# A change to a kernel

A Trainium2 kernel in raw Bass. Each change is traced through the code before it is run; then its result is given, and at the end why.

## The inputs

From the reference program:

~~~python
kernel_name = 'mk_sandwich_d1_jaxref_r4_25b3a3'
~~~

The reference program's inputs, by name, type and shape:

~~~text
L0_attn_x: float32 [16, 512, 256]
L0_attn_proj_local: float32 [256, 256]
L0_attn_proj_global: float32 [256, 256]
L0_attn_Wl_in: float32 [768, 256]
L0_attn_bl_in: float32 [768]
L0_attn_Wl_out: float32 [256, 256]
L0_attn_bl_out: float32 [256]
L0_attn_Wg_in: float32 [768, 256]
L0_attn_bg_in: float32 [768]
L0_attn_Wg_out: float32 [256, 256]
L0_attn_bg_out: float32 [256]
L0_attn_fusion_w: float32 [2]
L0_attn_ln_gamma: float32 [256]
L0_attn_ln_beta: float32 [256]
L0_ffn_w_router: float32 [256, 32]
L0_ffn_w_gate: float32 [32, 256, 256]
L0_ffn_w_up: float32 [32, 256, 256]
L0_ffn_w_down: float32 [32, 256, 256]
~~~

## The kernel

This version passes the check below. Parts that the changes do not touch are left out, as marked.

~~~python
import concourse.bass as bass
from concourse import mybir
from contextlib import ExitStack
E_PARTS_Q = (0, 0, 0, 1, 1, 2)
E_PARTS_K = (0, 1, 2, 0, 1, 0)
def attention_moe_program(nc, T, x, pT_l, pT_g, winT_l, winT_g, woT_l, woT_g, bqk_l, bqk_g, bv_l, bv_g,
                          bo_l, bo_g, fusion_w, gamma, beta, w_router, w_gate, w_up, w_down, out):
    f32, bf16, u32 = mybir.dt.float32, mybir.dt.bfloat16, mybir.dt.uint32
    ALU, ACT, AX = mybir.AluOpType, mybir.ActivationFunctionType, mybir.AxisListType
    P = 128
    D = 256
    NH, HD = 16, 16
    WIN = 256
    NW = T // WIN
    E = 32
# ... lines 16 to 19 left out
    UNITS = 24
    LU = 8
    GROUPS = 8
    NPART = 6 * HD
    KROWS = NPART + 3
    BROW = KROWS + 1
    CHUNKS = [(r, min(P, CAP - r)) for r in range(0, CAP, P)]
    NCH = len(CHUNKS)
    ROW = D + 4
    MEAN, RSTD, GATE, TOKEN = D, D + 1, D + 2, D + 3
    PIECES = [p_ for p_ in ((0, CAP // P, P), (CAP // P, 1, CAP % P)) if p_[1] * p_[2]]
# ... lines 31 to 33 left out
    def nth(w, per, k=0):
        i, c = w
        n = c * per + k + 1
        return n if i is None else i * (2 * per) + n
    def back(w, n=1):
        return (w[0], w[1] - n)
    def exists(w):
        return w[0] is not None or 0 <= w[1] < NW
    def num(w):
        return w[1] if w[0] is None else w[0] * 2 + w[1]
    def wait(eng, sem, w, per=1, k=0):
        if exists(w):
            eng.wait_ge(sem, nth(w, per, k))
    x_w = x.rearrange("b s f -> (b s) f").rearrange("(w q p) f -> w p q f", q=2, p=P)
# ... lines 48 to 50 left out
    with ExitStack() as ctx:
        def sb(name, shape, dt=f32, on=ctx):
            return on.enter_context(nc.sbuf_tensor(name, shape, dt))
        def sem(name):
            return ctx.enter_context(nc.semaphore(name))
# ... lines 56 to 59 left out
        onesb = sb("onesb", [P, P], bf16)
        iota_e = sb("iota_e", [P, E])
        mhalf = sb("mhalf", [P, 4])
        weff = sb("weff", [P, 2, 2, 3 * D])
        wo = sb("wo", [P, 4, D])
        bqk = sb("bqk", [P, 2, 4])
        bias_row = sb("bias_row", [P, D])
# ... lines 67 to 72 stand in the diff
        ve_e = sb("ve_e", [P, 2, NCH])
        rs_e = sb("rs_e", [P, 2, NCH])
        v_pad = sb("v_pad", [P, 2, 2, 2, NH, 32])
        xw = sb("xw", [P, 2, 2, D])
        xr = sb("xr", [P, 2, 2, D])
        xn = sb("xn", [P, 2, D])
        xnT = sb("xnT", [P, 2, WIN])
# ... lines 80 to 82 left out
        mx = sb("mx", [P, 2, 2, NH])
        mneg = sb("mneg", [P, 2, 2, NH])
        mparts = sb("mparts", [P, 2, 2, 3, NH], bf16)
        mT = sb("mT", [48, 2, WIN], bf16)
        OT = sb("OT", [P, 2, 4, WIN])
        rden = sb("rden", [P, 2, NH])
        On = sb("On", [P, 2, 2, D])
        OnT = sb("OnT", [P, 2, 2, WIN])
        fbuf = sb("fbuf", [P, 2, D])
        ybuf = sb("ybuf", [P, 2, D])
        xrow = sb("xrow", [P, 2, ROW])
        x1 = xrow[:, :, 0:D]
        left = sb("left", [P, 2])
        obuf = sb("obuf", [P, 2, D])
        xn2 = sb("xn2", [P, 2, D])
        xn2T = sb("xn2T", [P, 2, WIN])
# ... lines 99 to 110 left out
        base = sb("base", [P, E])
# ... lines 112 to 119 left out
        with ExitStack() as prep:
            pT = sb("pT", [P, 2, 2, D], on=prep)
            winT = sb("winT", [P, 2, 2, 3 * D], on=prep)
            bv = sb("bv", [P, 4], on=prep)
            bvb = sb("bvb", [P, 4, P], on=prep)
            bo = sb("bo", [P, 2, D], on=prep)
            fus = sb("fus", [P, 2], on=prep)
            fus_e = sb("fus_e", [P, 2], on=prep)
            fus_m = sb("fus_m", [P, 2], on=prep)
        with ExitStack() as attn:
            pt = sb("pt", [P, 8, 512], on=attn)
            stack = sb("stack", [P, 2, 2, 2, 8, 2, WIN], bf16, on=attn)
        with ExitStack() as experts:
            erows = sb("erows", [P, RING, NCH, ROW], on=experts)
            zb = sb("zb", [P, RING, NCH, D], on=experts)
            idx_e = sb("idx_e", [P, RING, NCH], u32, on=experts)
            eT = sb("eT", [P, 2, 2, CAP], on=experts)
            sg = sb("sg", [P, 2, CAP], on=experts)
# ... lines 138 to 145 stand in the diff
        fus_exp = sem("fus_exp")
        wo_ready = sem("wo_ready")
        bias_ps = sem("bias_ps")
        const_pool = sem("const_pool")
        const_dve = sem("const_dve")
        zeroed = sem("zeroed")
        x_in = [sem("x_in0"), sem("x_in1")]
# ... lines 153 to 166 left out
        v_ready = sem("v_ready")
        s1_full = sem("s1_full")
        s1_read = sem("s1_read")
# ... lines 170 to 215 left out
        oe_ready = sem("oe_ready")
        oe_out = [sem(f"oe_out{n}") for n in range(RING)]
        TR_USES = [("x2T", 3, x2T_ready, 1, 0), ("lg", 3, lg_ready, 1, 0), ("n_g0", 2, on_ready[1], 2, 0),
                   ("n_g1", 2, on_ready[1], 2, 1), ("mT_g", 1, mT_ready[1], 1, 0), ("oT_g", 2, onT_ready[1], 1, 0),
                   ("cs", 3, cs_read, 1, 0), ("op", 2, f_ready, 1, 0), ("n_l0", 1, on_ready[0], 2, 0),
                   ("n_l1", 1, on_ready[0], 2, 1), ("mT_l", 0, mT_ready[0], 1, 0), ("oT_l", 1, onT_ready[0], 1, 0)]
        PJ_USES = [("xnT", 0, xnT_ready, 1, 0), ("p0", 0, x32_ready, 4, 0), ("p1", 0, x32_ready, 4, 1),
# ... lines 223 to 234 stand in the diff
            eng.wait_ge(const_pool, 1)
            eng.wait_ge(sem, value)
        def wait_read(eng, uses, name, s, ago):
            at = [u[0] for u in uses].index(name)
            step, left = s, ago
            while left:
                at -= 1
                if at < 0:
                    at, step = len(uses) - 1, back(step)
                    if step[0] is None and step[1] < 0:
                        return
# ... lines 246 to 253 stand in the diff
            with eng.Fori(0, (NW - 6) // 2) as i:
                one((i, 4), 0)
                one((i, 5), 1)
            for s in range(NW - 2, NW + 3):
                one((None, s), s % 2)
        def expert_turns(eng, one, tail=0):
            turns = (E - RING) // RING
# ... lines 261 to 267 left out
        def eexists(e):
            return e[0] is not None or 0 <= e[1] < E
        def eth(e, per=1, k=0):
            i, n = e
            n = n * per + k + 1
            return n if i is None else i * (RING * per) + n
        def ering(e, size, per):
            i, n = e
            n = per * (n // size + 1)
            return n if i is None else i * (RING // size * per) + n
        def enum(e):
            return e[1] if e[0] is None else e[0] * RING + e[1]
        def alternate(w, per):
            i, n = w
            n = per * (n // 2 + 1)
            return n if i is None else i * per + n
        def stages(s):
            return [w if exists(w) else None for w in (s, back(s, 1), back(s, 2), back(s, 3))]
        def q_stack(par, b, h, lo, n, rows=KROWS):
            return stack[0:rows, par, b, 0, h % 8, h // 8, lo:lo + n]
        def k_stack(par, b, h, lo, n, rows=KROWS):
            return stack[0:rows, par, b, 1, h % 8, h // 8, lo:lo + n]
# ... lines 290 to 311 stand in the diff
            def expert_weights(e):
                r, before = e[1] % 3, (e[0], e[1] - 3)
                if eexists(before):
                    wait_alone(sp, gu_full, eth(before, 2, 1))
                for n in range(3):
                    if n == 2 and eexists(before):
                        wait_alone(sp, ye_full, eth(before))
                    sp.dma_start(ew[:, r, n, :, :], w_e[n][bass.ds(enum(e), 1)].rearrange("e p c f -> (e p) c f")
                                 ).then_inc((gu_in, gu_in, down_in)[n][r], 16)
            w_e = [w.rearrange("e (c p) f -> e p c f", p=P) for w in (w_gate, w_up, w_down)]
            def spread_parts(j, a, par):
                b, qk = j // 2, j % 2
                wait_alone(sp, lo_ready, nth(a, 4, j))
                for n, part in enumerate((E_PARTS_Q, E_PARTS_K)[qk]):
                    sp.dma_start(stack[HD * n:HD * n + HD, par, b, qk, :, :, :].rearrange("d h t n -> d h (t n)"),
                                 parts[:, j, part, :]).then_inc(spread[j], 16)
            def maxima_in(b, w, par):
                wait_alone(sp, mT_ready[b], nth(w, 1))
                sp.dma_start(stack[NPART:KROWS, par, b, 0, :, :, :].rearrange("r h t n -> r (h t) n"), mT[:, b, :]
                             ).then_inc(m_in[b], 16)
            def step(s, par):
                a, c, d, f = stages(s)
                ahead = back(s, -2)
                if a and (ahead[0] is not None or ahead[1] < NW):
                    wait_alone(sp, xn_ready, nth(a, 1))
                    sp.dma_start(xw[:, par, :, :], x_w[bass.ds(num(ahead), 1)].rearrange("w p q f -> (w p) q f")
                                 ).then_inc(x_in[par], 16)
                if a:
                    if exists(back(a, 2)):
                        wait_alone(sp, s2_full, nth(back(a, 2), UNITS, UNITS - 1))
# ... lines 342 to 348 left out
                if d:
                    if exists(back(d, 2)):
                        wait_alone(sp, x1_ready, nth(back(d, 2), 1))
                    sp.dma_start(xr[:, par, :, :], x_w[bass.ds(num(d), 1)].rearrange("w p q f -> (w p) q f")
                                 ).then_inc(xr_in[par], 16)
                if f:
                    wait_alone(sp, o_ready, nth(f, 1))
                    sp.dma_start(out_w[bass.ds(num(f), 1)].rearrange("w p q f -> (w p) q f"), obuf[:, :, :]).then_inc(o_out, 16)
                if a:
                    maxima_in(0, a, par)
                if s[0] is None and s[1] < 3:
                    for n in range(s[1], ZDMAS, 3):
                        zero_slots(n)
                if s[0] is None and s[1] == NW - 2:
                    for e in range(3):
                        expert_weights((None, e))
            steps(sp, step)
            sp.wait_ge(pv_full, GROUPS * NW)
            sp.wait_ge(scat, 32 * NW)
            rows_e = slots_d.rearrange("(e r) f -> e r f", e=E)
            def expert(e):
                r, before = e[1] % RING, (e[0], e[1] - RING)
                if eexists(before):
                    wait_alone(sp, oe_ready, eth(before))
                for n, (lo, m) in enumerate(CHUNKS):
                    sp.dma_start(erows[0:m, r, n, :], rows_e[bass.ds(enum(e), 1), lo:lo + m, :].rearrange("e r f -> (e r) f")
                                 ).then_inc(er_in[r], 16)
                if e[0] is not None or e[1] >= 3:
                    expert_weights(e)
            expert_turns(sp, expert)
            sp.wait_ge(o_out, 16 * NW)
            for r in range(RING):
                sp.wait_ge(oe_out[r], 16 * NCH * len(range(r, E, RING)))
        @block.gpsimd
        def _(pool):
# ... lines 384 to 389 left out
            pool.iota(left[:, :], pattern=[[-P, 2]], base=T, channel_multiplier=-1, allow_small_or_imprecise_dtypes=True)
            pool.iota(iota_e[:, :], pattern=[[1, E]], base=0, channel_multiplier=0, allow_small_or_imprecise_dtypes=True)
            pool.drain()
            for m in (ident, identb):
                pool.affine_select(out=m[:, :], in_=m[:, :], compare_op=ALU.not_equal, fill=1.0,
                                   base=0, pattern=[[-1, P]], channel_multiplier=1)
            pool.affine_select(out=tri[:, :], in_=tri[:, :], compare_op=ALU.is_gt, fill=0.0,
# ... lines 397 to 402 stand in the diff
                pool.tensor_tensor(rstd[:, n, :], ve[:, n, :], mhalf[:, 0:2], ALU.pow).then_inc(ln_rstd[n], 1)
            def remainder(j, a):
                wait(pool, hi_ready, a, 4, j)
                if j < 2:
                    wait(pool, mid_ready, back(a), 4, j + 2)
                else:
# ... lines 409 to 415 left out
            def step(s, par):
                a, c, d, f = stages(s)
                nxt = back(s, -1)
                if a:
                    for j in range(4):
                        remainder(j, a)
                        if j == 3 and (nxt[0] is not None or nxt[1] < NW):
# ... lines 423 to 433 left out
                if d:
                    inv_std(1, d)
                    wait(pool, n1_ready, d)
                    pool.tensor_tensor(ybuf[:, :, :], fbuf[:, :, :], gamma_row[:, :].unsqueeze(1).to_broadcast([P, 2, D]), ALU.mult)
                    pool.drain()
                    pool.tensor_tensor(ybuf[:, :, :], ybuf[:, :, :], beta_row[:, :].unsqueeze(1).to_broadcast([P, 2, D]), ALU.add
# ... lines 440 to 444 left out
                    wait(pool, xn2_ready, back(d))
                    pool.wait_ge(xr_in[par], xr_count(d))
                    pool.tensor_tensor(x1[:, :, :], ybuf[:, :, :], xr[:, par, :, :], ALU.add).then_inc(x1_ready, 1)
                    inv_std(3, d)
                    inv_std(4, d)
            def xr_count(d):
# ... lines 451 to 463 stand in the diff
            def expert(e):
                last, old = back(e), back(e, 2)
                if eexists(old):
                    r = old[1] % RING
                    pool.wait_ge(ne_ready, eth(old))
                    for lo, n, m in PIECES:
                        done = pool.tensor_tensor(zb[0:m, r, lo:lo + n, :], zb[0:m, r, lo:lo + n, :],
                                                  erows[0:m, r, lo:lo + n, 0:D], ALU.add)
                    done.then_inc(oe_ready, 1)
                    wait_alone(pool, oe_ready, eth(old))
                    for n, (lo, m) in enumerate(CHUNKS):
                        pool.indirect_dma_start(
                            out=out_t, out_offset=bass.IndirectOffsetOnAxis(ap=idx_e[0:m, r, n:n + 1], axis=0),
                            in_=zb[0:m, r, n, :], in_offset=None, bounds_check=T - 1, oob_is_err=False).then_inc(oe_out[r], 16)
                if eexists(last):
                    pool.wait_ge(ve_ready, eth(last))
                    pool.tensor_tensor(rs_e[:, last[1] % 2, :], ve_e[:, last[1] % 2, :], mhalf[:, 0:NCH], ALU.pow
                                       ).then_inc(rs_ready, 1)
# ... lines 482 to 487 stand in the diff
            for b in range(2):
                for c in range(2):
                    act.wait_ge(w_fold, n + 1)
                    act.activation(weff[:, b, c, 0:512].rearrange("p (x d h) -> p x d h", d=HD, h=8),
                                   banks[2 * (n // 2 % 2)][:, :].rearrange("p (x h d) -> p x d h", d=HD, h=8), ACT.Copy)
                    act.wait_ge(w_fold, n + 2)
                    act.activation(weff[:, b, c, 512:768], banks[2 * (n // 2 % 2) + 1][:, 0:256], ACT.Copy).then_inc(w_fold_out, 1)
                    n += 2
            def exps(u, c):
                wait(act, s2_full, c, UNITS, u)
                if u < 8:
                    wait(act, pv_full, back(c), GROUPS, 6 + u // 4)
                elif u < 16:
# ... lines 501 to 503 left out
                act.activation(pt[:, u % 8, :], S2[u % 2][:, :], ACT.Exp).then_inc(p_ready, 1)
            def values_out(g, c):
                wait(act, pv_full, c, GROUPS, g)
                b = g // 4
                wait(act, nrm_full[b], back(c), 2, 1)
                act.activation(OT[:, b, g % 4, :], PV[:, 0:WIN], ACT.Copy).then_inc(ot_ready, 1)
            def projected(j, a, par):
# ... lines 511 to 517 stand in the diff
                last.then_inc(x32_ready, 1)
            def v_out(q, a, par):
# ... lines 520 to 526 stand in the diff
                if exists(back(a)):
                    act.wait_ge(m_in[b], nth(back(a), 16, 15))
                act.activation(mT[:, b, :], TR[0:48, 0:WIN // 2].bitcast(bf16), ACT.Copy).then_inc(mT_ready[b], 1)
            def onT_out(b, w):
                wait(act, onT_full[b], w)
                wait(act, o_full, back(w))
                act.activation(OnT[:, b, :, :].rearrange("p t n -> p (t n)"), TR[:, :], ACT.Copy).then_inc(onT_ready[b], 1)
            def step(s, par):
                a, c, d, f = stages(s)
                for k in range(UNITS):
                    if c:
                        exps(k, c)
                        if k in GROUP_AT:
                            values_out(GROUP_AT[k], c)
                    if d and k == LAST_GROUP_AT:
                        values_out(GROUPS - 1, d)
# ... lines 543 to 549 stand in the diff
                        act.activation(xn2T[:, :, :].rearrange("p c n -> p (c n)"), TR[:, :], ACT.Copy).then_inc(x2T_ready, 1)
                    for j in range(4):
                        if a and k == AT[f"p{j}"]:
                            projected(j, a, par)
                    if c and k == AT["mT_g"]:
                        maxima_out(1, c)
                    for q in range(2):
                        if a and k == AT[f"v{q}"]:
                            v_out(q, a, par)
                    if d and k == AT["oT_g"]:
                        onT_out(1, d)
                    if f and k == AT["gate"]:
# ... lines 562 to 571 left out
            def transposed(e):
                act.wait_ge(eT_full, eth(e))
                for c in range(2):
                    last = act.activation(eT[:, e[1] % 2, c, :], banks[c][:, 0:CAP], ACT.Copy)
                last.then_inc(eT_ready, 1)
            def expert(e):
                for m in range(2):
# ... lines 579 to 581 left out
                    act.activation(sg[:, m, :], banks[2 + 2 * m][:, 0:CAP], ACT.Silu).then_inc(sg_ready, 1)
# ... lines 583 to 587 left out
        def _(dve):
            dve.memset(zeros[:, :], 0.0)
            dve.memset(base[:, :], 0.0)
            dve.memset(mv_e[:, :, :, :], 0.0)
            dve.memset(v_pad[:, :, :, :, :, :], 0.0)
            dve.drain()
            for p_ in range(2):
                for q in range(2):
# ... lines 596 to 602 stand in the diff
            dve.drain()
            dve.tensor_scalar(fus_m[:, 0:1], fus_m[:, 1:2], -1.0, None, ALU.mult).then_inc(fus_sem, 1)
            dve.wait_ge(fus_exp, 1)
            dve.reduce_sum(fus_m[:, 1:2], fus_e[:, :], AX.X)
            dve.drain()
            dve.reciprocal(fus_m[:, 1:2], fus_m[:, 1:2])
            dve.drain()
            dve.tensor_scalar(fus_e[:, :], fus_e[:, :], fus_m[:, 1:2], None, ALU.mult)
            dve.drain()
            for b in range(2):
                dve.tensor_scalar(wo[:, 2 * b:2 * b + 2, :], wo[:, 2 * b:2 * b + 2, :], fus_e[:, b:b + 1], None, ALU.mult)
                dve.tensor_scalar(bo[:, b, :], bo[:, b, :], fus_e[:, b:b + 1], None, ALU.mult)
            dve.drain()
            dve.tensor_tensor(bias_row[:, :], bo[:, 0, :], bo[:, 1, :], ALU.add).then_inc(wo_ready, 1)
# ... lines 617 to 626 stand in the diff
                    dve.bn_stats(bst[:, n, q, :], src[:, q, :])
                dve.drain()
                for q in range(2):
                    dve.bn_aggr(mv[:, n, q, :], bst[:, n, q, :])
                dve.drain()
                dve.tensor_scalar(ve[:, n, :], mv[:, n, :, 1], EPS, None, ALU.add).then_inc(ln_var[n], 1)
            def norm(n, dst, src, sem, w):
                wait(dve, ln_rstd[n], w)
                for q in range(2):
                    last = dve.tensor_scalar(dst[:, q, :], src[:, q, :], mv[:, n, q, 0:1], rstd[:, n, q:q + 1],
                                             ALU.subtract, ALU.mult)
                last.then_inc(sem, 1)
            def first_stats(w, par):
                dve.wait_ge(x_in[par], alternate(w, 16))
                stats(0, xw[:, par, :, :], w)
            def first_norm(w, par):
                wait(dve, xnT_full, back(w))
                norm(0, xn, xw[:, par, :, :], xn_ready, w)
            def high_part(j, a):
                wait(dve, x32_ready, a, 4, j)
                if exists(back(a)):
                    dve.wait_ge(spread[j], nth(back(a), 96, 95))
                dve.tensor_copy(parts[:, j, 0, :], x32[:, j % 2, :]).then_inc(hi_ready, 1)
            def mid_part(j, a):
                wait(dve, rest_ready, a, 4, j)
                dve.tensor_copy(parts[:, j, 1, :], rest[:, j % 2, :]).then_inc(mid_ready, 1)
            def maximum(u, a):
# ... lines 654 to 664 stand in the diff
                wait(dve, mT_full[b], back(a))
                dve.tensor_scalar(mparts[:, b, :, 0, :], mx[:, b, :, :], -1.0, None, ALU.mult)
                dve.drain()
                dve.scalar_tensor_tensor(mneg[:, b, :, :], mx[:, b, :, :], -1.0, mparts[:, b, :, 0, :], ALU.mult, ALU.subtract)
                dve.drain()
                dve.tensor_copy(mparts[:, b, :, 1, :], mneg[:, b, :, :])
                dve.drain()
                dve.tensor_tensor(mparts[:, b, :, 2, :], mneg[:, b, :, :], mparts[:, b, :, 1, :], ALU.subtract
                                  ).then_inc(mparts_ready[b], 1)
            def normalise(b, q, w):
                wait(dve, nrm_full[b], w, 2, q)
                src = TR[:, :].rearrange("p (h m) -> p h m", m=32)
                dve.reciprocal(rden[:, b, :], src[:, :, HD])
                dve.drain()
                wait(dve, onT_full[b], back(w))
                dve.tensor_tensor(On[:, b, q, :].rearrange("p (h d) -> p h d", d=HD), src[:, :, 0:HD],
                                  rden[:, b, :].unsqueeze(2).to_broadcast([P, NH, HD]), ALU.mult).then_inc(on_ready[b], 1)
            def route_top(d):
                wait(dve, lg_full, d)
                wait(dve, gsum_ready, back(d))
                dve.tensor_copy(lg[:, :, :], TR[:, 0:2 * E].rearrange("p (q e) -> p q e", q=2))
                dve.drain()
                for q in range(2):
                    dve.max(top[:, q, :], lg[:, q, :])
                dve.drain()
# ... lines 690 to 692 left out
                dve.drain()
                dve.tensor_copy(idx_f[:, :], top_i[:, :, 0])
                dve.drain()
# ... lines 696 to 699 left out
            def route_slot(d):
                wait(dve, cs_full, d)
                dve.tensor_tensor(pos[:, :, :], TR[:, 0:2 * E].rearrange("p (q e) -> p q e", q=2),
                                  base[:, :].unsqueeze(1).to_broadcast([P, 2, E]), ALU.add)
                wait(dve, gsum_ready, d)
                dve.reciprocal(gate1[:, :], gsum[:, :])
                dve.drain()
                dve.tensor_tensor(base[:, :], TR[:, 2 * E:3 * E], base[:, :], ALU.add).then_inc(cs_read, 1)
                dve.tensor_tensor(posh[:, :, :], pos[:, :, :], hot[:, :, :], ALU.mult)
                dve.drain()
                dve.reduce_sum(pos1[:, :], posh[:, :, :], AX.X)
                dve.drain()
                dve.tensor_scalar(okf[:, :], pos1[:, :], float(CAP), None, ALU.is_lt)
                dve.scalar_tensor_tensor(slotf[:, :], idx_f[:, :], float(CAP), pos1[:, :], ALU.mult, ALU.add)
                dve.drain()
# ... lines 715 to 717 left out
                dve.drain()
# ... lines 719 to 721 left out
                dve.tensor_scalar(left[:, :], left[:, :], -float(WIN), None, ALU.add)
            def step(s, par):
                a, c, d, f = stages(s)
                nxt = back(s, -1)
                first = a and (nxt[0] is not None or nxt[1] < NW)
                for k in range(UNITS):
# ... lines 728 to 745 left out
                    if first and k == AT["norm0"]:
                        first_stats(nxt, 1 - par)
                    if first and k == AT["norm0"] + 1:
                        first_norm(nxt, 1 - par)
                    if f and k == AT["cs"]:
                        route_slot(f)
                    if a and k == AT["split_l"]:
                        split_maxima(0, a)
                    if a:
                        for u in S1_AT.get(k, ()):
                            maximum(u, a)
                    if d and k == AT["op"]:
                        wait(dve, o_full, d)
                        wait(dve, y_ready, back(d))
                        dve.tensor_tensor(fbuf[:, :, :], TR[:, :].rearrange("p (q f) -> p q f", q=2),
                                          bias_row[:, :].unsqueeze(1).to_broadcast([P, 2, D]), ALU.add).then_inc(f_ready, 1)
                        dve.drain()
# ... lines 763 to 778 left out
                    if d and k == AT["stats_xn2"]:
                        dve.drain()
# ... lines 781 to 784 left out
            def norms(e):
# ... lines 786 to 789 left out
                for lo, n, m in PIECES:
                    dve.tensor_scalar(idx_e[0:m, r, lo:lo + n], erows[0:m, r, lo:lo + n, TOKEN], -1.0, float(T), ALU.mult, ALU.add)
                for n, (lo, m) in enumerate(CHUNKS):
                    last = dve.tensor_scalar(zb[0:m, r, n, :], erows[0:m, r, n, 0:D], erows[0:m, r, n, MEAN:MEAN + 1],
                                             erows[0:m, r, n, RSTD:RSTD + 1], ALU.subtract, ALU.mult)
                last.then_inc(xe_ready, 1)
            def expert(e):
# ... lines 797 to 799 left out
                if eexists(old):
                    r, b = old[1] % RING, old[1] % 2
                    dve.wait_ge(rs_ready, eth(old))
                    for n, (lo, m) in enumerate(CHUNKS):
# ... lines 804 to 806 left out
                if eexists(e):
                    for m in range(2):
                        dve.wait_ge(sg_ready, eth(e, 2, m))
                        dve.tensor_tensor(hT[:, e[1] % 2, m, :], banks[3 + 2 * m][:, 0:CAP], sg[:, m, :], ALU.mult).then_inc(h_ready, 1)
                if eexists(last):
                    r, b = last[1] % RING, last[1] % 2
                    dve.wait_ge(ye_full, eth(last))
                    for n, (lo, m) in enumerate(CHUNKS):
                        done = dve.scalar_tensor_tensor(zb[0:m, r, n, :], banks[6 + n // 2][0:m, n % 2 * D:(n % 2 + 1) * D],
                                                        erows[0:m, r, n, GATE:GATE + 1], zb[0:m, r, n, :], ALU.mult, ALU.add)
                    done.then_inc(ze_ready, 1)
                    dve.drain()
                    for n, (lo, m) in enumerate(CHUNKS):
                        dve.bn_stats(bst_e[0:m, n, :], zb[0:m, r, n, :])
                    dve.drain()
                    for n, (lo, m) in enumerate(CHUNKS):
                        dve.bn_aggr(mv_e[0:m, b, n, :], bst_e[0:m, n, :])
                    dve.drain()
                    dve.tensor_scalar(ve_e[:, b, :], mv_e[:, b, :, 1], EPS, None, ALU.add).then_inc(ve_ready, 1)
            norms((None, 0))
# ... lines 827 to 833 stand in the diff
                    if n >= 4:
                        pe.wait_ge(w_fold_out, n // 2 - 1)
                    for half, (lo, width) in enumerate(((0, 512), (512, 256))):
                        for kc in range(2):
                            last = pe.matmul(banks[2 * (n // 2 % 2) + half][:, 0:width], pT[:, b, kc, c * P:(c + 1) * P],
                                             winT[:, b, kc, lo:lo + width], start=(kc == 0), stop=(kc == 1))
                        last.then_inc(w_fold, 1)
                    n += 2
            pe.wait_ge(wo_ready, 1)
# ... lines 843 to 849 stand in the diff
                if u == 0:
                    for j in (0, 1):
                        pe.wait_ge(spread[j], nth(c, 96, 95))
                    pe.wait_ge(m_in[0], nth(c, 16, 15))
                if u == LU:
                    for j in (2, 3):
                        pe.wait_ge(spread[j], nth(c, 96, 95))
                    pe.wait_ge(m_in[1], nth(c, 16, 15))
                if u >= 2:
                    wait(pe, p_ready, c, UNITS, u - 2)
                else:
                    wait(pe, p_ready, back(c), UNITS, UNITS - 2 + u)
                bank = S2[u % 2]
                if u < LU:
                    pe.matmul(bank[:, :], identb[:, :], tri[:, :].unsqueeze(1).to_broadcast([P, 4, P]), start=True, stop=False)
                    for h2 in range(2):
                        for j in range(2):
                            h = 2 * u + h2
                            last = pe.matmul(bank[:, (2 * h2 + j) * P:(2 * h2 + j + 1) * P], k_stack(par, 0, h, j * P, P),
                                             q_stack(par, 0, h, j * P, P), start=False, stop=(h2 == 1 and j == 1))
                else:
                    diagonal = bank[:, :].rearrange("p (a n) -> p a n", n=P)[:, 0:4:3, :]
                    pe.matmul(diagonal, identb[:, :], tri[:, :].unsqueeze(1).to_broadcast([P, 2, P]), start=True, stop=False)
                    for kb in range(2):
                        for qb in range(2):
                            last = pe.matmul(bank[:, (2 * kb + qb) * P:(2 * kb + qb + 1) * P],
                                             k_stack(par, 1, u - LU, kb * P, P, BROW), q_stack(par, 1, u - LU, qb * P, P, BROW),
                                             start=False, stop=(kb == 1 and qb == 1))
                last.then_inc(s2_full, 1)
            def values(g, c, par):
                wait(pe, ot_ready, c if g else back(c), GROUPS, (g - 1) % GROUPS)
                if g < 4:
                    wait(pe, p_ready, c, UNITS, 2 * g + 1)
                    for j in range(2):
                        for h4 in range(4):
                            last = pe.matmul(PV[32 * h4:32 * h4 + 32, j * P:(j + 1) * P], v_pad[:, par, j, 0, 4 * g + h4, :],
                                             pt[:, (2 * g + h4 // 2) % 8, (2 * (h4 % 2) + j) * P:(2 * (h4 % 2) + j + 1) * P],
                                             start=True, stop=True)
                else:
                    u0 = LU + 4 * (g - 4)
                    wait(pe, p_ready, c, UNITS, u0 + 3)
                    for kb in range(2):
                        for h4 in range(4):
                            last = pe.matmul(PV[32 * h4:32 * h4 + 32, 0:WIN], v_pad[:, par, kb, 1, 4 * (g - 4) + h4, :],
# ... lines 894 to 901 stand in the diff
                                         xnT[:, c, :], start=(c == 0), stop=(c == 1))
                last.then_inc(pj_full, 1)
# ... lines 904 to 910 stand in the diff
                if u == 0:
                    for j in (0, 1):
                        pe.wait_ge(spread[j], nth(a, 96, 95))
# ... lines 914 to 924 stand in the diff
                            last = pe.matmul(bank[:, (2 * n + j) * P:(2 * n + j + 1) * P], q_stack(par, 0, 2 * u + n, j * P, P, NPART),
                                             k_stack(par, 0, 2 * u + n, j * P, P, NPART), start=True, stop=True)
                        elif j == 0:
                            last = pe.matmul(bank[:, n * WIN:(n + 1) * WIN], q_stack(par, 1, u - LU, n * P, P, NPART),
                                             k_stack(par, 1, u - LU, 0, WIN, NPART), start=True, stop=True)
                last.then_inc(s1_full, 1)
            def four_transposes(src, sem_full):
                for n in range(4):
                    last = pe.transpose(TR[:, n * P:(n + 1) * P], src(n), ident[:, :])
                last.then_inc(sem_full, 1)
            def maxima_T(b, a, s):
                pe.wait_ge(const_pool, 1)
                wait_read(pe, TR_USES, ("mT_l", "mT_g")[b], s, 1)
                wait_alone(pe, mparts_ready[b], nth(a, 1))
                trb = TR[:, :].bitcast(bf16)
# ... lines 940 to 943 left out
                wait_read(pe, TR_USES, f"n_{'lg'[b]}{q}", s, 1)
                wait(pe, ot_ready, w, GROUPS, 3 + 4 * b)
                four_transposes(lambda n: OT[:, b, n, q * P:(q + 1) * P], nrm_full[b])
            def out_T(b, w, s):
                wait_read(pe, TR_USES, f"oT_{'lg'[b]}", s, 1)
                wait(pe, on_ready[b], w, 2, 1)
# ... lines 950 to 955 stand in the diff
                        if k in GROUP_AT:
                            values(GROUP_AT[k], c, 1 - par)
# ... lines 958 to 966 stand in the diff
                    if f and k == AT["x2T"]:
                        wait_read(pe, TR_USES, "x2T", s, 1)
                        wait(pe, xn2_ready, f)
                        four_transposes(lambda n: xn2[:, n % 2, n // 2 * P:(n // 2 + 1) * P], x2T_full)
                    if a and k == AT["p0"]:
                        wait(pe, xnT_ready, a)
                    for j in range(4):
# ... lines 974 to 978 left out
                    if f and k == AT["lg"]:
                        wait_read(pe, TR_USES, "lg", s, 1)
                        wait(pe, x2T_ready, f)
                        for q in range(2):
                            for n in range(2):
                                last = pe.matmul(TR[:, q * E:(q + 1) * E], xn2T[:, n, q * P:(q + 1) * P], wr[:, n, :],
# ... lines 985 to 991 left out
                    if c and k == AT["mT_g"]:
                        maxima_T(1, c, s)
                    if d and k == AT["oT_g"]:
                        out_T(1, d, s)
                    if f and k == AT["cs"]:
                        wait_read(pe, TR_USES, "cs", s, 1)
                        wait(pe, hot_ready, f)
                        pe.matmul(TR[:, 0:E], earlier[:, :], hot[:, 0, :], start=True, stop=True)
                        pe.matmul(TR[:, E:2 * E], earlier[:, :], hot[:, 1, :], start=True, stop=False)
                        pe.matmul(TR[:, E:2 * E], onesb[:, :], hot[:, 0, :], start=False, stop=True)
                        pe.matmul(TR[:, 2 * E:3 * E], onesb[:, :], hot[:, 0, :], start=True, stop=False)
                        pe.matmul(TR[:, 2 * E:3 * E], onesb[:, :], hot[:, 1, :], start=False, stop=True).then_inc(cs_full, 1)
                    if d and k == AT["op"]:
# ... lines 1005 to 1007 left out
                        for q in range(2):
                            for n in range(4):
                                last = pe.matmul(TR[:, q * D:(q + 1) * D], OnT[:, n // 2, n % 2, q * P:(q + 1) * P], wo[:, n, :],
# ... lines 1011 to 1016 left out
                    if a:
                        for u in S1_AT.get(k, ()):
                            row_scores(u, a, par)
            steps(pe, step)
            def transposes(e):
# ... lines 1022 to 1024 left out
                for c in range(2):
                    for n, (lo, m) in enumerate(CHUNKS):
                        last = pe.transpose(banks[c][:, lo:lo + m], zb[0:m, e[1] % RING, n, c * P:(c + 1) * P], ident[0:m, 0:m])
                last.then_inc(eT_full, 1)
            def gate_up(e):
                pe.wait_ge(gu_in[e[1] % 3], ering(e, 3, 32))
                pe.wait_ge(eT_ready, eth(e))
                for m in range(2):
                    if eexists(back(e)):
                        pe.wait_ge(h_ready, eth(back(e), 2, m))
                    for n in range(2):
                        for c in range(2):
                            last = pe.matmul(banks[2 + 2 * m + n][:, 0:CAP], ew[:, e[1] % 3, n, c, m * P:(m + 1) * P], eT[:, e[1] % 2, c, :],
                                             start=(c == 0), stop=(c == 1))
                    last.then_inc(gu_full, 1)
            def down(e):
# ... lines 1041 to 1044 left out
                for n, (lo, m) in enumerate(CHUNKS):
                    for c in range(2):
                        last = pe.matmul(banks[6 + n // 2][0:m, n % 2 * D:(n % 2 + 1) * D], hT[:, e[1] % 2, c, lo:lo + m],
# ... lines 1048 to 1059 left out
def kernel(**inputs):
# ... lines 1061 to 1067 left out
    for name, a in arrays.items():
        args[name] = nc.dram_tensor(name, a.shape, mybir.dt.from_np(a.dtype), kind="ExternalInput").ap()
    args["out"] = nc.dram_tensor("out", shape, mybir.dt.float32, kind="ExternalOutput").ap()
# ... lines 1071 to 1073 left out
def layouts(inputs):
# ... lines 1075 to 1085 left out
    out["fusion_w"] = a["fusion_w"]
    out["gamma"] = a["ln_gamma"]
    out["beta"] = a["ln_beta"]
    for n in ("w_router", "w_gate", "w_up", "w_down"):
        out[n] = a[n]
    return out
~~~

## The check

Each version is built for the chip and then run in the instruction-level simulator with its race detector on. The run must end, and the outputs must be finite and agree with the reference within bounds. A version can fail by a data race, a semaphore race, a deadlock, NaN or inf, wrong values, a read of memory that it has not written, or a refusal by the build. The simulator fills memory that was never written with NaN and refuses most reads of bytes that still belong to an earlier tile.

## Change 1, to the kernel above

~~~diff
--- before.py
+++ after.py
@@ -67,6 +67,7 @@
         gamma_row = sb("gamma_row", [P, D])
         beta_row = sb("beta_row", [P, D])
         wr = sb("wr", [P, 2, E])
+        behind = sb("behind", [BROW - NPART, 3, 2, P], bf16)
         zeros = sb("zeros", [P, ROW])
         ew = sb("ew", [P, 3, 3, 2, D])
         mv_e = sb("mv_e", [P, 2, NCH, 2])
@@ -138,8 +139,11 @@
             hT = sb("hT", [P, 2, 2, CAP], on=experts)
             bst_e = sb("bst_e", [P, NCH, 6], on=experts)
         banks = [ctx.enter_context(nc.psum_tensor(f"bank{n}", [P, 512], f32)) for n in range(8)]
-        S1, S2, PV, PJ, TR = banks[0:2], banks[2:4], banks[4], banks[5:7], banks[7]
+        S2, PV, PJ, TR = banks[2:4], banks[4], banks[5:7], banks[7]
+        S1 = PJ + banks[0:2]
         w_in = sem("w_in")
+        wo_in = sem("wo_in")
+        behind_in = sem("behind_in")
         w_fold = sem("w_fold")
         w_fold_out = sem("w_fold_out")
         fus_sem = sem("fus_sem")
@@ -223,12 +227,12 @@
                    ("p2", 0, x32_ready, 4, 2), ("p3", 0, x32_ready, 4, 3), ("v0", 0, v_ready, 2, 0),
                    ("v1", 0, v_ready, 2, 1)]
         AT = {"xnT": 0, "x2T": 0, "split_g": 0, "p0": 1, "lg": 1, "p1": 2, "top": 2, "p2": 3, "n_g0": 3, "p3": 4,
-              "n_g1": 4, "norm0": 4, "v0": 5, "mT_g": 5, "gate": 5, "v1": 6, "oT_g": 6, "cs": 7, "op": 8, "split_l": 10,
+              "n_g1": 4, "norm0": 4, "v0": 5, "mT_g": 5, "gate": 5, "v1": 6, "oT_g": 6, "cs": 7, "op": 8, "split_l": 11,
               "f1": 10, "n_l0": 11, "n_l1": 12, "stats_y": 12, "mT_l": 13, "oT_l": 14, "z": 14, "stats_x1": 17, "xn2": 20,
               "stats_xn2": 22, "o_norm": 1}
         GROUP_AT = {3: 0, 5: 1, 7: 2, 9: 3, 13: 4, 17: 5, 21: 6}
         LAST_GROUP_AT = 1
-        S1_AT = {6: (0, 1), 7: (2, 3), 8: (4, 5), 9: (6, 7), 10: (8, 9), 11: (10, 11), **{k: (k,) for k in range(12, 24)}}
+        S1_AT = {**{k: (2 * k - 14, 2 * k - 13) for k in range(7, 14)}, **{k: (k,) for k in range(14, 24)}}
         def wait_alone(eng, sem, value):
             if not isinstance(value, int):
                 value = eng.to_reg(value)
@@ -246,8 +250,8 @@
                 w = back(step, uses[at][1])
                 left -= exists(w)
             eng.wait_ge(uses[at][2], nth(w, uses[at][3], uses[at][4]))
-        def pj_bank(name, par):
-            return PJ[([u[0] for u in PJ_USES].index(name) + par) % 2]
+        def pj_bank(name):
+            return PJ[[u[0] for u in PJ_USES].index(name) % 2]
         def steps(eng, one):
             for s in range(4):
                 one((None, s), s % 2)
@@ -290,22 +294,23 @@
         block = ctx.enter_context(nc.Block())
         @block.sync
         def _(sp):
-            for b, (p_, w_, o_, k_, v_, c_) in enumerate(((pT_l, winT_l, woT_l, bqk_l, bv_l, bo_l),
-                                                          (pT_g, winT_g, woT_g, bqk_g, bv_g, bo_g))):
+            for w in range(2):
+                sp.dma_start(xw[:, w, :, :], x_w[w]).then_inc(x_in[w], 16)
+            for b, (p_, w_) in enumerate(((pT_l, winT_l), (pT_g, winT_g))):
                 sp.dma_start(pT[:, b, :, :], p_.rearrange("(c p) n -> p c n", p=P)).then_inc(w_in, 16)
                 sp.dma_start(winT[:, b, :, :], w_.rearrange("(c p) n -> p c n", p=P)).then_inc(w_in, 16)
-                sp.dma_start(wo[:, 2 * b:2 * b + 2, :], o_.rearrange("(c p) n -> p c n", p=P)).then_inc(w_in, 16)
-                sp.dma_start(bqk[:, b, :], k_).then_inc(w_in, 16)
-                sp.dma_start(bv[:, 2 * b:2 * b + 2], v_).then_inc(w_in, 16)
-                sp.dma_start(bo[:, b, :], c_.partition_broadcast(P)).then_inc(w_in, 16)
-            sp.dma_start(fus[:, :], fusion_w.partition_broadcast(P)).then_inc(w_in, 16)
-            sp.dma_start(gamma_row[:, :], gamma.partition_broadcast(P)).then_inc(w_in, 16)
-            sp.dma_start(beta_row[:, :], beta.partition_broadcast(P)).then_inc(w_in, 16)
-            sp.dma_start(wr[:, :, :], w_router.rearrange("(c p) n -> p c n", p=P)).then_inc(w_in, 16)
-            for w in range(2):
-                sp.dma_start(xw[:, w, :, :], x_w[w]).then_inc(x_in[w], 16)
+            sp.dma_start(gamma_row[:, :], gamma.partition_broadcast(P)).then_inc(wo_in, 16)
+            sp.dma_start(beta_row[:, :], beta.partition_broadcast(P)).then_inc(wo_in, 16)
+            sp.dma_start(wr[:, :, :], w_router.rearrange("(c p) n -> p c n", p=P)).then_inc(wo_in, 16)
             sp.wait_ge(w_fold, 8)
+            sp.wait_ge(bias_ps, 1)
             sp.wait_ge(const_dve, 1)
+            sp.wait_ge(const_pool, 1)
+            for p_ in range(2):
+                for kind, (b, qk, lo, hi) in enumerate(((0, 1, NPART, KROWS), (1, 1, NPART, BROW), (1, 0, KROWS, BROW))):
+                    sp.dma_start(stack[lo:hi, p_, b, qk, :, :, :].rearrange("r h t n -> r (h t) n"),
+                                 behind[lo - NPART:hi - NPART, kind, :, :].rearrange("r a n -> r (a n)").unsqueeze(1).to_broadcast([hi - lo, NH, WIN])
+                                 ).then_inc(behind_in, 16)
             def zero_slots(n):
                 dst = slots_d.rearrange("(p g) f -> p g f", p=P)[:, n * ZREP:min((n + 1) * ZREP, NSLOT // P), :]
                 sp.dma_start(dst, zeros[:, :].unsqueeze(1).to_broadcast(list(dst.shape))).then_inc(zeroed, 16)
@@ -397,6 +402,11 @@
                                base=0, pattern=[[-1, P]], channel_multiplier=1)
             pool.affine_select(out=earlier[:, :], in_=earlier[:, :], compare_op=ALU.is_gt, fill=0.0,
                                base=0, pattern=[[1, P]], channel_multiplier=-1)
+            pool.memset(behind[:, :, :, :], 1.0)
+            pool.drain()
+            for kind, tile in ((1, 0), (2, 1)):
+                pool.affine_select(out=behind[:, kind, tile, :], in_=behind[:, kind, tile, :], compare_op=ALU.not_equal, fill=0.0,
+                                   base=-(BROW - 1 - NPART), pattern=[[0, P]], channel_multiplier=1)
             pool.drain().then_inc(const_pool, 1)
             def inv_std(n, w):
                 wait(pool, ln_var[n], w)
@@ -451,13 +461,6 @@
                 i, n = d
                 n = 16 * (n // 2 + 1)
                 return n if i is None else i * 16 + n
-            pool.wait_ge(const_dve, 2)
-            for p_ in range(2):
-                for qk, base0, step_a in ((0, 7, -4), (1, 3, 4)):
-                    rows = stack[NPART:BROW, p_, 1, qk, :, :, :].rearrange("r h t (a n) -> r (h t) a n", a=2)
-                    last = pool.affine_select(out=rows, in_=rows, compare_op=ALU.not_equal, fill=0.0, base=base0,
-                                              pattern=[[0, NH], [step_a, 2], [0, P]], channel_multiplier=-1)
-            pool.drain().then_inc(const_pool, 1)
             inv_std(0, (None, 0))
             steps(pool, step)
             pool.wait_ge(o_out, 16 * NW)
@@ -482,6 +485,12 @@
             expert_turns(pool, expert, tail=2)
         @block.scalar
         def _(act):
+            act.dma_start(fus[:, :], fusion_w.partition_broadcast(P)).then_inc(wo_in, 16)
+            for b, (o_, k_, v_, c_) in enumerate(((woT_l, bqk_l, bv_l, bo_l), (woT_g, bqk_g, bv_g, bo_g))):
+                act.dma_start(bv[:, 2 * b:2 * b + 2], v_).then_inc(wo_in, 16)
+                act.dma_start(bqk[:, b, :], k_).then_inc(wo_in, 16)
+                act.dma_start(wo[:, 2 * b:2 * b + 2, :], o_.rearrange("(c p) n -> p c n", p=P)).then_inc(wo_in, 16)
+                act.dma_start(bo[:, b, :], c_.partition_broadcast(P)).then_inc(wo_in, 16)
             act.wait_ge(fus_sem, 1)
             act.activation(fus_e[:, :], fus[:, :], ACT.Exp, bias=fus_m[:, 0:1]).then_inc(fus_exp, 1)
             n = 0
@@ -511,7 +520,7 @@
                 wait(act, pj_full, a, 4, j)
                 wait(act, rest_ready, a if j >= 2 else back(a), 4, (j - 2) % 4)
                 b, qk = j // 2, j % 2
-                bank = pj_bank(f"p{j}", par)
+                bank = pj_bank(f"p{j}")
                 for t in range(2):
                     last = act.activation(x32[:, j % 2, t * WIN:(t + 1) * WIN], bank[:, t * WIN:(t + 1) * WIN], ACT.Identity,
                                           bias=bqk[:, b, 2 * qk + t:2 * qk + t + 1], scale=QSCALE if qk == 0 else 1.0)
@@ -520,7 +529,7 @@
                 wait(act, v_full, a, 2, q)
                 wait(act, pv_full, back(a, 2), GROUPS, GROUPS - 1)
                 act.activation(v_pad[:, par, q, :, :, 0:HD],
-                               pj_bank(f"v{q}", par)[:, :].rearrange("p (b h d) -> p b h d", b=2, d=HD), ACT.Copy
+                               pj_bank(f"v{q}")[:, :].rearrange("p (b h d) -> p b h d", b=2, d=HD), ACT.Copy
                                ).then_inc(v_ready, 1)
             def maxima_out(b, a):
                 wait(act, mT_full[b], a)
@@ -543,7 +552,7 @@
                     if a and k == AT["xnT"]:
                         wait(act, xnT_full, a)
                         wait(act, v_full, back(a), 2, 1)
-                        act.activation(xnT[:, :, :].rearrange("p c n -> p (c n)"), pj_bank("xnT", par)[:, :], ACT.Copy
+                        act.activation(xnT[:, :, :].rearrange("p c n -> p (c n)"), pj_bank("xnT")[:, :], ACT.Copy
                                        ).then_inc(xnT_ready, 1)
                     if f and k == AT["x2T"]:
                         wait(act, x2T_full, f)
@@ -596,7 +605,7 @@
                     for b in range(2):
                         dve.memset(v_pad[:, p_, q, b, :, HD:HD + 1], 1.0)
             dve.drain().then_inc(const_dve, 1)
-            dve.wait_ge(w_in, 16 * 16)
+            dve.wait_ge(wo_in, 16 * 12)
             dve.tensor_copy(bvb[:, :, :], bv[:, :].unsqueeze(2).to_broadcast([P, 4, P]))
             dve.reduce_max(fus_m[:, 1:2], fus[:, :], AX.X)
             dve.tensor_scalar(bqk[:, :, 0:2], bqk[:, :, 0:2], QSCALE, None, ALU.mult)
@@ -617,10 +626,6 @@
             dve.wait_ge(bias_ps, 1)
             dve.drain()
             dve.tensor_tensor(bias_row[:, :], TR[:, 0:D], bias_row[:, :], ALU.add)
-            dve.wait_ge(w_fold, 8)
-            for p_ in range(2):
-                for b in range(2):
-                    dve.memset(stack[NPART:BROW, p_, b, :, :, :, :].rearrange("r x h t n -> r (x h t n)"), 1.0)
             dve.drain().then_inc(const_dve, 1)
             def stats(n, src, w):
                 for q in range(2):
@@ -654,11 +659,11 @@
                 wait(dve, s1_full, a, UNITS, u)
                 if u < LU:
                     dst = mx[:, 0, :, :].rearrange("p q (h t) -> p t h q", t=2)[:, u // 4, (2 * u) % 8:(2 * u) % 8 + 2, :]
-                    src = S1[u % 2][:, :].rearrange("p (h q n) -> p h q n", h=2, q=2)
+                    src = S1[u % 4][:, :].rearrange("p (h q n) -> p h q n", h=2, q=2)
                 else:
                     h = u - LU
                     dst = mx[:, 1, :, 2 * (h % 8) + h // 8]
-                    src = S1[u % 2][:, :].rearrange("p (q n) -> p q n", q=2)
+                    src = S1[u % 4][:, :].rearrange("p (q n) -> p q n", q=2)
                 dve.reduce_max(dst, src, AX.X).then_inc(s1_read, 1)
             def split_maxima(b, a):
                 dve.drain()
@@ -827,7 +832,7 @@
             expert_turns(dve, expert, tail=2)
         @block.tensor
         def _(pe):
-            pe.wait_ge(w_in, 16 * 16)
+            pe.wait_ge(w_in, 16 * 4)
             n = 0
             for b in range(2):
                 for c in range(2):
@@ -843,7 +848,7 @@
             for c in range(4):
                 last = pe.matmul(TR[:, 0:D], bvb[:, c, :], wo[:, c, :], start=(c == 0), stop=(c == 3))
             last.then_inc(bias_ps, 1)
-            pe.wait_ge(const_pool, 2)
+            pe.wait_ge(const_pool, 1)
             pe.wait_ge(w_fold_out, 4)
             pe.wait_ge(const_dve, 2)
             def scores(u, c, par):
@@ -894,8 +899,9 @@
                                              pt[:, (u0 + h4) % 8, kb * WIN:(kb + 1) * WIN], start=(kb == 0), stop=(kb == 1))
                 last.then_inc(pv_full, 1)
             def project(j, a, s, par):
-                wait_read(pe, PJ_USES, f"p{j}", s, 2)
-                bank, b, qk = pj_bank(f"p{j}", par), j // 2, j % 2
+                if j:
+                    wait_read(pe, PJ_USES, f"p{j}", s, 2)
+                bank, b, qk = pj_bank(f"p{j}"), j // 2, j % 2
                 for t in range(2):
                     for c in range(2):
                         last = pe.matmul(bank[:, t * WIN:(t + 1) * WIN], weff[:, b, c, qk * D + t * P:qk * D + (t + 1) * P],
@@ -904,7 +910,7 @@
             def project_v(q, a, s, par):
                 wait_read(pe, PJ_USES, f"v{q}", s, 2)
                 for c in range(2):
-                    last = pe.matmul(pj_bank(f"v{q}", par)[:, :], xnT[:, c, q * P:(q + 1) * P], weff[:, :, c, 2 * D:3 * D],
+                    last = pe.matmul(pj_bank(f"v{q}")[:, :], xnT[:, c, q * P:(q + 1) * P], weff[:, :, c, 2 * D:3 * D],
                                      start=(c == 0), stop=(c == 1))
                 last.then_inc(v_full, 1)
             def row_scores(u, a, par):
@@ -914,11 +920,13 @@
                 if u == LU:
                     for j in (2, 3):
                         pe.wait_ge(spread[j], nth(a, 96, 95))
-                if u >= 2:
-                    wait(pe, s1_read, a, UNITS, u - 2)
-                else:
-                    wait(pe, s1_read, back(a), UNITS, UNITS - 2 + u)
-                bank = S1[u % 2]
+                if u >= 4:
+                    wait(pe, s1_read, a, UNITS, u - 4)
+                elif u >= 2:
+                    wait(pe, s1_read, back(a), UNITS, UNITS - 4 + u)
+                elif u == 0:
+                    wait(pe, v_ready, a, 2, 1)
+                bank = S1[u % 4]
                 for n in range(2):
                     for j in range(2):
                         if u < LU:
@@ -950,6 +958,8 @@
                 four_transposes(lambda n: On[:, b, n % 2, n // 2 * P:(n // 2 + 1) * P], onT_full[b])
             def step(s, par):
                 a, c, d, f = stages(s)
+                if s[0] is None and s[1] == 1:
+                    pe.wait_ge(behind_in, 6 * 16)
                 for k in range(UNITS):
                     if c:
                         scores(k, c, 1 - par)
@@ -958,9 +968,9 @@
                     if d and k == LAST_GROUP_AT:
                         values(GROUPS - 1, d, par)
                     if a and k == AT["xnT"]:
-                        wait_read(pe, PJ_USES, "xnT", s, 2)
+                        wait(pe, s1_read, back(a), UNITS, UNITS - 3)
                         wait(pe, xn_ready, a)
-                        bank = pj_bank("xnT", par)
+                        bank = pj_bank("xnT")
                         for n in range(4):
                             last = pe.transpose(bank[:, n * P:(n + 1) * P], xn[:, n % 2, n // 2 * P:(n // 2 + 1) * P], ident[:, :])
                         last.then_inc(xnT_full, 1)
~~~

### Trace

1. Hunks in order.
- A new SBUF tile `behind` `[4, 3, 2, 128]` bf16.
- `S1` becomes four banks, `PJ + banks[0:2]` = banks 5, 6, 0, 1. New semaphores are `wo_in` and `behind_in`.
- `split_l` moves from 10 to 11, and `S1_AT` is rewritten.
- `pj_bank` loses its parity.
- SP: x loads go first, `w_in` covers four DMAs, `wo_in` covers three, and six DMAs now fill the stack constant rows.
- Pool builds `behind`; its old stack selects and the second `const_pool` increment go.
- ACT issues nine loads on `wo_in`.
- DVE waits on `wo_in`; its stack memsets go; `maximum` reads `S1[u % 4]`.
- PE: the waits on `w_in`, `const_pool`, p0, xnT and `row_scores` change, and a `behind_in` wait is added.

2. Load counts. `w_in`: pT and winT for two branches is 4, and PE waits `16 * 4` = 64. `wo_in`: gamma, beta, wr from SP (3), fus (1), and 4 × 2 on ACT (8) make 12; DVE waits `16 * 12` = 192. Each wait is for the full total, so no partial sum from two queues can satisfy it. Who consumes these without a direct wait? ACT reads `fus` after `fus_sem`, which DVE posts after its `wo_in` wait. ACT reads `bqk` later still, behind that drain. Pool reads gamma after `n1_ready`, from DVE. PE reads `wo` after `wo_ready` and `wr` after `const_dve` 2. All are transitively covered.

3. Start-up cycle? SP waits `w_fold` 8, `bias_ps` 1, `const_dve` 1, `const_pool` 1. The fold needs `w_in` and ACT's `w_fold_out`; ACT needs `fus_sem`, from DVE after `wo_in`; every one of those DMAs is issued ahead of any wait on its queue. `bias_ps` needs `wo_ready`, from DVE. Pool's `const_pool` no longer depends on DVE in the printed lines. Nothing there waits on SP's later work, so no cycle forms.

4. Contents of `behind`. NPART = 96, KROWS = 99, BROW = 100. After `memset` 1.0 and a drain, the select has value -3 + p, so it puts 0 only at p = 3, for (kind 1, tile 0) and (kind 2, tile 1). The removed selects: for qk 0, 7 - 4a - p is zero at a = 1, p = 3; for qk 1, 3 + 4a - p is zero at a = 0, p = 3. The DMA list gives kind 1 to (b 1, qk 1) and kind 2 to (b 1, qk 0), which matches. The drain before the selects and the one carrying `const_pool` order Pool's work and SP's read of the tile.

5. Are all rows still written before being read? The old memset covered rows 96–99 of both branches and both sides. Now b0 K gets 96–98, b1 K gets 96–99, b1 Q gets 99. Q rows 96–98 come from `maxima_in`, waited through `m_in`. b0 row 99 is unwritten, but the b0 `q_stack`/`k_stack` calls use 99 rows or 96, so it is never read. Row scores use only 96 rows.

6. DMA shapes. Destination `[r, 16, 256]`; source `[r, 256]` unsqueezed and broadcast to `[r, 16, 256]`, with the halves of 256 being tiles 0 and 1. The repetition is on the source; the Trainium skill's DMA page permits a repeating source and forbids only a repeated destination. Six DMAs give 96 = `6 * 16`. PE waits at `s == (None, 1)`, before the first `scores` of window 0, since c exists first there. Later rows are never rewritten by these DMAs.

7. Aliasing with `prep`. pT, winT, bv, bvb, bo and the fus tiles take about 20.5 KB; pt takes 16384 bytes and the stack follows. Any overlap is with tensors read by the fold (`w_fold` 8), by the bias matmul (`bias_ps`) or by DVE before `wo_ready`; SP waits for all of these before writing the stack.

8. S1 and PJ banks, the riskiest part. Fixed assignment: xnT → 5, p0 → 6, p1 → 5, p2 → 6, p3 → 5, v0 → 6, v1 → 5. Row units: u = 0, 4, …, 20 on 5; 1, …, 21 on 6; 22 on 0; 23 on 1.
- xnT overwrites bank 5 after u 20 of the previous window. Its wait, `s1_read` with `UNITS - 3`, is unit 21, count 22, so it covers 20 and 21.
- p0 has no `wait_read` now. Does bank 6 still hold u 21? That same wait, earlier on PE, covers it.
- p1 with ago 2 reaches xnT (`xnT_ready`); p2 reaches p0, p3 p1, v0 p2, v1 p3. All are same-bank predecessors.
- u 0 waits `v_ready` of a with k 1, count 2, so both v reads are finished; u 1 on bank 6 follows from it.
- u 2 and u 3 wait units 22 and 23 of the previous window; u ≥ 4 waits u - 4. The middle trip u 12 waits for 8; the last, u 23, waits for 19.
In window 0 the absent waits meet banks 0 and 1 used by the fold, which `w_fold_out` 4 closes, while banks 5 and 6 are untouched.

9. `S1_AT` run: k 7 → (0, 1), 8 → (2, 3), … 13 → (12, 13), then 14 → 14 … 23 → 23: all 24 once, in order. `split_maxima(0)` at k 11 precedes that k's maxima; units 0–7 were read at 7–10. `maxima_T` at k 13 comes later than the split, so `mparts_ready` arrives.

10. A new cycle from `v_ready` at k 7? PE issues v1 at k 6; ACT's `v_out` at 6 needs that and `pv_full` of window a-2, group 7, issued at k 1. ACT's exps through 6 need scores already issued. xnT's wait at k 0 needs DVE through k 21 of the previous step, whose row scores PE issued already. No loop appears, including at step 0, where `back(a)` does not exist.

11. Expert phase: banks 5 and 6 are now last read by DVE maxima, before `norms` in DVE order. PE's first expert work depends on `zb`, written after them; the exact wait is in left-out lines.

12. Space grows by 1536 bytes per partition; the total cannot be formed from the printed lines, and a rough sum leaves several KiB.

13. Weighing: no fault survived. The riskiest new access is p0 into bank 6 without its own wait, closed by `wait(pe, s1_read, back(a), UNITS, UNITS - 3)`. The forecast is a pass, with residual risk in unseen lines and the space total.

Verdict before the run: it passes the check (chance of passing: 90 in 100).

### Result

The version passed the check.

## Why change 1 passed

A near version read memory that it had not written, or went out of bounds:

~~~text
RuntimeError: Attempt to read data for sbuf tensor mx (id: 34) accessed memory that's partially uninitialized
~~~

From that version to this one:

~~~diff
--- before.py
+++ after.py
@@ -228,5 +228,5 @@
                    ("v1", 0, v_ready, 2, 1)]
         AT = {"xnT": 0, "x2T": 0, "split_g": 0, "p0": 1, "lg": 1, "p1": 2, "top": 2, "p2": 3, "n_g0": 3, "p3": 4,
-              "n_g1": 4, "norm0": 4, "v0": 5, "mT_g": 5, "gate": 5, "v1": 6, "oT_g": 6, "cs": 7, "op": 8, "split_l": 10,
+              "n_g1": 4, "norm0": 4, "v0": 5, "mT_g": 5, "gate": 5, "v1": 6, "oT_g": 6, "cs": 7, "op": 8, "split_l": 11,
               "f1": 10, "n_l0": 11, "n_l1": 12, "stats_y": 12, "mT_l": 13, "oT_l": 14, "z": 14, "stats_x1": 17, "xn2": 20,
               "stats_xn2": 22, "o_norm": 1}
~~~

The place most easily broken is the order inside one DVE step. The new `S1_AT`, `{k: (2 * k - 14, 2 * k - 13) for k in range(7, 14)}`, runs units 6 and 7 at k 10, where the old table ran them at 9. In `step`, `if a and k == AT["split_l"]` stands before the loop that calls `maximum(u, a)`, so a split at k 10 would come ahead of that trip's maxima. `"split_l": 11` keeps it behind all eight local units. `dve.drain()` at the head of `split_maxima` then lets them finish.

The near version differs only in `"split_l": 10`. In window 0, units 6 and 7, which fill heads 12 to 15 of `mx[:, 0, :, :]`, were not yet written when the split read all 16. Its message, "sbuf tensor mx ... partially uninitialized", fits that. The reading instruction is likely the `tensor_scalar` on `mx[:, b, :, :]`, as the message does not name it. Later windows would have read the previous window's maxima (not run).

The reused banks 5 and 6 hold because `wait(pe, s1_read, back(a), UNITS, UNITS - 3)` means 22 reads of the previous window, so units 20 and 21 are done. The deciding rule, a read before its write, comes from the code and the message.

On a chip. No chip run of this version is shown, and a pass in the simulator leaves that open.

The trace in hindsight. Step 9 decided it: it places units 0 to 7 at k 7 to 10 and the split at k 11, ahead of that trip's maxima, which is the order that the near version broke. Step 8 closes the bank reuse; its banks 5, 6, 0, 1 and the counts recount correctly. Step 11 leaves the exact expert wait to left-out lines, step 9's `maxima_T` call at k 13 is not printed, step 2's `n1_ready` producer is not printed, and step 12's "several KiB" is a guess. The pass settles those doubts for the check: the build found space and the run ended.

To carry over. When a change moves the trips at which producers run in a hand-made schedule, list every consumer trip and check its place before or after the producers inside the same trip, starting with the first window, where nothing stale hides the gap.
